# Chunked gated delta-rule attention followed by a soft mixture of experts

A Trainium2 kernel in raw Bass, and a series of changes to it. Each change is traced through the code, then its result is given.

Each engine has its own instruction stream inside `nc.Block()`, and semaphores alone order the streams. `attention` runs `NCH` = 16 chunks of 128 time steps with the four batches in two groups: the vector engine and gpsimd do the normalisation, the tensor engine fills PSUM banks, the scalar and vector engines read them out, and a state `R` is carried from chunk to chunk. It stores `x1` and the high and low fp16 parts of the normalised rows in DRAM, and a closing block clears its semaphores. `moe` then loops over `B` = 4 batches: logits go into `L`, a dispatch softmax and an MLP run in two halves `v` of the 1024 slots, and a combine softmax adds the result to `x1`. Buffers indexed by `p` alternate between even and odd tiles, and the waits on them name the count that belongs to their trip.

## The inputs

The reference program's inputs, by name, type and shape:

~~~text
L0_attn_x: float32 [4, 2048, 256]
L0_attn_Wq: float32 [256, 128]
L0_attn_bq: float32 [128]
L0_attn_Wk: float32 [256, 128]
L0_attn_bk: float32 [128]
L0_attn_Wv: float32 [256, 128]
L0_attn_bv: float32 [128]
L0_attn_Wa: float32 [256, 1]
L0_attn_ba: float32 [1]
L0_attn_Wb: float32 [256, 1]
L0_attn_bb: float32 [1]
L0_attn_Wg: float32 [256, 128]
L0_attn_bg: float32 [128]
L0_attn_Wo: float32 [128, 256]
L0_attn_bo: float32 [256]
L0_ffn_gamma_x: float32 [256]
L0_ffn_gamma_slot: float32 [256]
L0_ffn_slot_embeds: float32 [8, 128, 256]
L0_ffn_w1: float32 [256, 1024]
L0_ffn_w2: float32 [1024, 256]
~~~

## The kernel

This version passes the check below. Parts that the changes do not touch are left out, as marked.

~~~python
import math
from contextlib import ExitStack
import concourse.bass as bass
import numpy as np
from concourse import mybir
F32 = mybir.dt.float32
F16 = mybir.dt.float16
ALU = mybir.AluOpType
ACT = mybir.ActivationFunctionType
AX = mybir.AxisListType
P = 128
B = 4
T = 2048
D = 256
C = 128
KD = D // P
NCH = T // P
NG = 2
GB = B // NG
NL = 7
KVW = 2 * C + 2
LN_EPS = 1e-5
RMS_GUARD = 1e-24 / D
NORM_EPS2 = 1e-24
C_ID, C_MASK = 0, P
CONSTW = P * (1 + NL)
def constants():
    s, t = np.arange(P)[:, None], np.arange(P)[None, :]
    parts = [np.eye(P)]
    for l in range(NL):
        h = 1 << l
        m = (s // (2 * h) == t // (2 * h)) & (s // h % 2 == 0) & (t // h % 2 == 1)
        parts.append(m * (-1.0 if l == 0 else 1.0))
    return np.concatenate([np.asarray(p, np.float32) for p in parts], axis=1)
def attention(nc, io, x1_dram, X_dram, XT_dram):
    held = []
    with ExitStack() as ctx:
        def sb(name, shape, dt=F32):
            return ctx.enter_context(nc.sbuf_tensor(name, shape, dt))
        def per_group(name, shape, dt=F32):
            return [sb(f"{name}{g}", shape, dt) for g in range(NG)]
        def sem(name):
            held.append(ctx.enter_context(nc.semaphore("a_" + name)))
            return held[-1]
        def sems(name):
            return [sem(f"{name}{g}") for g in range(NG)]
        const = sb("a_const", [P, CONSTW])
        ident = const[:, C_ID:C_ID + P]
        ident16 = sb("a_ident16", [P, P], F16)
        wkv = sb("wkv", [P, KD, KVW])
# ... lines 51 to 53 left out
        bq = sb("bq", [P, 1])
        bg = sb("bg", [P, 1])
        bo = sb("bo", [P, D])
        neg_half = sb("a_neg_half", [P, GB])
        ln_eps = sb("a_ln_eps", [P, GB])
        zeros = sb("a_zeros", [P, P])
        table = sb("a_table", [P, 1])
        x = per_group("x", [P, GB, D])
        xres = per_group("xres", [P, GB, D])
        stats = per_group("stats", [P, GB, 6])
        mv = per_group("mv", [P, GB, 2])
        rstd = per_group("rstd", [P, GB])
        xn = per_group("xn", [P, GB, D])
# ... lines 67 to 81 left out
        M = per_group("M", [P, GB, P])
        moff = per_group("moff", [P, NL, GB, P])
        Z = per_group("Z", [P, GB, P])
        ZT = per_group("ZT", [P, GB, P])
        P1T = per_group("P1T", [P, GB, P])
        X0 = per_group("X0", [P, GB, C])
        S = per_group("S", [P, GB, C])
        R = per_group("R", [P, GB, C])
        U = per_group("U", [P, GB, C])
        UT = per_group("UT", [P, GB, P])
        PT = per_group("PT", [P, GB, P])
        OT = per_group("OT", [P, GB, P])
# ... lines 94 to 102 left out
        XT = per_group("XT", [P, 2, KD, GB, P], F16)
        bank = [[ctx.enter_context(nc.psum_tensor(f"a_bank{g}{n}", [P, 512], F32)) for n in range(4)]
                for g in range(NG)]
        def half(g, n, h=0):
            return bank[g][n][:, h * GB * P:(h + 1) * GB * P].rearrange("p (b t) -> p b t", b=GB)
# ... lines 108 to 115 left out
                "x_in x_read xres_ok stats_ok mv_ok rstd_a rstd_ok xn_ok xnT_ps xnT_ok kv_ps kv_ok qg_ps "
                "qg_ok ab_ok kn_ok krn_a krn_ok kh_ok abc_ps kT_ps kT_ok gam_ok gbc_ok scaled_ok khd_ok "
                "kk_ps M_ok z_half moff_ok ZT_ps ZT_ok P1T_ps P1T_ok Z_ps Z_ok kr_ps X0_ok S_ok "
                "U_ps U_ok R_ps R_ok UT_ps UT_ok sc_ps PT_ok OT_ps OT_ok y_ps x1_ok x1_out "
                "stats2_ok mv2_ok guard_ok var2_ok rvar_ok xf_ok Xh_ok Xl_ok XT_ps XT_ok X_out").split()]
        N_CONSTS = 13 * 16
        work = ExitStack()
        block = work.enter_context(nc.Block())
        @block.sync
        def _(sp):
            def bcast(v, n):
                return v.rearrange("(a n) -> a n", a=1).broadcast_to([P, n])
            for dst, src in (
                (const[:, :], io["const"]),
                (wkv[:, :, 0:C], io["L0_attn_Wk"].rearrange("(k p) n -> p k n", p=P)),
                (wkv[:, :, C:2 * C], io["L0_attn_Wv"].rearrange("(k p) n -> p k n", p=P)),
                (wkv[:, :, 2 * C:2 * C + 1], io["L0_attn_Wa"].rearrange("(k p) n -> p k n", p=P)),
                (wkv[:, :, 2 * C + 1:], io["L0_attn_Wb"].rearrange("(k p) n -> p k n", p=P)),
                (wqg[:, :, 0:C], io["L0_attn_Wq"].rearrange("(k p) n -> p k n", p=P)),
                (wqg[:, :, C:], io["L0_attn_Wg"].rearrange("(k p) n -> p k n", p=P)),
                (wo[:, :], io["L0_attn_Wo"]),
                (bkv[:, 0:C], bcast(io["L0_attn_bk"], C)),
                (bkv[:, C:2 * C], bcast(io["L0_attn_bv"], C)),
                (bkv[:, 2 * C:2 * C + 1], bcast(io["L0_attn_ba"], 1)),
                (bkv[:, 2 * C + 1:], bcast(io["L0_attn_bb"], 1)),
                (bo[:, :], bcast(io["L0_attn_bo"], D)),
            ):
                sp.dma_start(dst, src, allow_slow_non_contiguous=True).then_inc(consts_in, 16)
            def load(i, n):
                for g in range(NG):
                    sp.wait_ge(xn_ok[g], n)
                    sp.wait_ge(xres_ok[g], n)
                    sp.dma_start(x[g][:, :, :], io["L0_attn_x"][g * GB:(g + 1) * GB, bass.ds(i * P, P), :]
                                 .rearrange("b p d -> p b d")).then_inc(x_in[g], 16)
            def store_parts(i, n):
                for g in range(NG):
                    gb = slice(g * GB, (g + 1) * GB)
                    sp.wait_ge(Xh_ok[g], n)
                    sp.dma_start(X_dram[0, gb, bass.ds(i * P, P), :].rearrange("b p d -> p b d"),
                                 Xh[g][:, :, :]).then_inc(X_out[g], 16)
                    sp.wait_ge(Xl_ok[g], n)
                    sp.dma_start(X_dram[1, gb, bass.ds(i * P, P), :].rearrange("b p d -> p b d"),
                                 Xl[g][:, :, :]).then_inc(X_out[g], 16)
                    sp.wait_ge(consts_in, N_CONSTS)
                    sp.wait_ge(XT_ok[g], n)
                    sp.dma_start(XT_dram[:, :, gb, bass.ds(i * P, P)],
                                 XT[g][:, :, :, :, :].rearrange("p s k b t -> p (s k) b t")).then_inc(X_out[g], 16)
            load(0, 1)
            with sp.Fori(0, NCH - 1) as i:
                n = sp.snap(i + 1)
                load(n, i + 2)
                store_parts(i, n)
            store_parts(NCH - 1, NCH)
        @block.gpsimd
        def _(pool):
            pool.dma_start(bq[:, :], io["L0_attn_bq"].rearrange("(p n) -> p n", n=1),
                           allow_slow_non_contiguous=True).then_inc(cols_in, 16)
            pool.dma_start(bg[:, :], io["L0_attn_bg"].rearrange("(p n) -> p n", n=1),
                           allow_slow_non_contiguous=True).then_inc(cols_in, 16)
            pool.memset(ln_eps[:, :], LN_EPS)
            pool.memset(neg_half[:, :], -0.5).then_inc(pool_consts, 1)
            pool.wait_ge(pool_consts, 1)
            pool.wait_ge(consts_in, N_CONSTS)
            for g in range(NG):
                pool.sem_inc(xres_ok[g], 1)
            with pool.Fori(0, NCH) as i:
                n = pool.snap(i + 1)
                for g in range(NG):
                    pool.wait_ge(mv_ok[g], n)
                    pool.tensor_tensor(rstd[g][:, :], mv[g][:, :, 1], ln_eps[:, :], ALU.add).then_inc(rstd_a[g], 1)
                    pool.wait_ge(rstd_a[g], n)
                    pool.tensor_tensor(rstd[g][:, :], rstd[g][:, :], neg_half[:, :], ALU.pow).then_inc(rstd_ok[g], 1)
                for g in range(NG):
                    pool.wait_ge(x_in[g], 16 * n)
                    pool.wait_ge(x1_ok[g], n)
                    pool.tensor_tensor(xres[g][:, :, :], x[g][:, :, :],
                                       bo[:, :].rearrange("p (a d) -> p a d", a=1).broadcast_to([P, GB, D]),
                                       ALU.add).then_inc(xres_ok[g], 1)
                for g in range(NG):
                    pool.wait_ge(pool_consts, 1)
                    pool.wait_ge(kn_ok[g], n)
                    pool.tensor_scalar(krn[g][:, :], kn2[g][:, :], NORM_EPS2, None, ALU.max).then_inc(krn_a[g], 1)
                    pool.wait_ge(krn_a[g], n)
                    pool.tensor_tensor(krn[g][:, :], krn[g][:, :], neg_half[:, :], ALU.pow).then_inc(krn_ok[g], 1)
                for g in range(NG):
                    pool.wait_ge(gbc_ok[g], n)
                    pool.wait_ge(kT_ok[g], n)
                    pool.tensor_tensor(kTg[g][:, :, :], kT[g][:, :, :], gbc[g][:, :, :], ALU.mult)
                    pool.wait_ge(qg_ok[g], n)
                    pool.tensor_tensor(qTg[g][:, :, :], qT[g][:, :, :], gbc[g][:, :, :], ALU.mult)\
                        .then_inc(scaled_ok[g], 1)
                for g in range(NG):
                    pool.wait_ge(M_ok[g], n)
                    m0 = const[:, C_MASK:C_MASK + P].rearrange("p (a t) -> p a t", a=1).broadcast_to([P, GB, P])
                    pool.tensor_tensor(moff[g][:, 0], M[g][:, :, :], m0, ALU.mult).then_inc(z_half[g], 1)
                    pool.wait_ge(z_half[g], n)
                    pool.tensor_tensor(Z[g][:, :, :], moff[g][:, 0],
                                       ident.rearrange("p (a t) -> p a t", a=1).broadcast_to([P, GB, P]),
                                       ALU.add).then_inc(moff_ok[g], 1)
                for l in range(1, NL):
                    for g in range(NG):
                        ml = const[:, C_MASK + l * P:C_MASK + (l + 1) * P]
                        pool.tensor_tensor(moff[g][:, l], M[g][:, :, :],
                                           ml.rearrange("p (a t) -> p a t", a=1).broadcast_to([P, GB, P]),
                                           ALU.mult).then_inc(moff_ok[g], 1)
                for g in range(NG):
                    pool.wait_ge(var2_ok[g], n)
                    pool.tensor_tensor(rvar[g][:, :], var2[g][:, :], neg_half[:, :], ALU.pow).then_inc(rvar_ok[g], 1)
        @block.vector
        def _(dve):
            dve.wait_ge(consts_in, N_CONSTS)
            dve.tensor_copy(ident16[:, :], ident)
            dve.memset(zeros[:, :], 0.0).then_inc(dve_consts, 1)
            for g in range(NG):
                dve.memset(R[g][:, :, :], 0.0).then_inc(R_ok[g], 1)
            for g in range(NG):
                dve.sem_inc(xn_ok[g], 1)
                dve.sem_inc(x1_ok[g], 1)
            dve.wait_ge(dve_consts, 1)
            dve.wait_ge(consts_in, N_CONSTS)
            with dve.Fori(0, NCH) as i:
                n = dve.snap(i + 1)
                for g in range(NG):
                    dve.wait_ge(x_in[g], 16 * n)
                    for b in range(GB):
                        last = dve.bn_stats(stats[g][:, b, :], x[g][:, b, :])
                    last.then_inc(stats_ok[g], 1)
                    dve.wait_ge(dve_consts, 1)
                    dve.wait_ge(stats_ok[g], n)
                    for b in range(GB):
                        last = dve.bn_aggr(mv[g][:, b, :], stats[g][:, b, :])
                    last.then_inc(mv_ok[g], 1)
                for g in range(NG):
                    dve.wait_ge(rstd_ok[g], n)
                    for b in range(GB):
                        last = dve.tensor_scalar(xn[g][:, b, :], x[g][:, b, :], mv[g][:, b, 0:1],
                                                 rstd[g][:, b:b + 1], ALU.subtract, ALU.mult)
                    last.then_inc(xn_ok[g], 1)
                for g in range(NG):
                    dve.wait_ge(kv_ps[g], n)
                    for b in range(GB):
                        last = dve.tensor_tensor(kvab[g][:, b, :], bank[g][1 + b][:, 0:KVW], bkv[:, :], ALU.add)
                    last.then_inc(kv_ok[g], 1)
                for g in range(NG):
                    dve.wait_ge(krn_ok[g], n)
                    for b in range(GB):
                        last = dve.tensor_scalar(kh[g][:, b, :], kvab[g][:, b, 0:C], krn[g][:, b:b + 1], None,
                                                 ALU.mult)
                    last.then_inc(kh_ok[g], 1)
                for g in range(NG):
                    dve.wait_ge(abc_ps[g], n)
                    for b in range(GB):
                        last = dve.tensor_tensor_scan(gam[g][:, b, :], half(g, 0)[:, b, :], ident, 0.0,
                                                      ALU.mult, ALU.add)
                    last.then_inc(gam_ok[g], 1)
                    for b in range(GB):
                        last = dve.tensor_tensor_scan(gbc[g][:, b, :], half(g, 0)[:, b, :], zeros[:, :], 1.0,
                                                      ALU.mult, ALU.add)
                    last.then_inc(gbc_ok[g], 1)
                    dve.wait_ge(gam_ok[g], n)
                    for b in range(GB):
                        last = dve.tensor_scalar(khd[g][:, b, :], kh[g][:, b, :], gam[g][:, b, P - 1:P], None,
                                                 ALU.mult)
                    last.then_inc(khd_ok[g], 1)
                for g in range(NG):
                    dve.wait_ge(kk_ps[g], n)
                    for b in range(GB):
                        last = dve.scalar_tensor_tensor(M[g][:, b, :], half(g, 2)[:, b, :], ab[g][:, b, 1:2],
                                                        gam[g][:, b, :], ALU.mult, ALU.mult)
                    last.then_inc(M_ok[g], 1)
                for g in range(NG):
                    dve.wait_ge(kr_ps[g], n)
                    dve.tensor_tensor(X0[g][:, :, :], kvab[g][:, :, C:2 * C], half(g, 2, 0), ALU.subtract)\
                        .then_inc(X0_ok[g], 1)
                    dve.tensor_copy(S[g][:, :, :], half(g, 2, 1)).then_inc(S_ok[g], 1)
                for l in range(1, NL):
                    for g in range(NG):
                        dve.wait_ge(Z_ps[g], (NL - 1) * i + l)
# ... lines 294 to 316 left out
                for g in range(NG):
# ... lines 318 to 320 left out
                    last.then_inc(stats2_ok[g], 1)
                    dve.wait_ge(dve_consts, 1)
                    dve.wait_ge(stats2_ok[g], n)
                    for b in range(GB):
# ... lines 325 to 342 left out
        @block.scalar
        def _(act):
            act.wait_ge(cols_in, 32)
            for g in range(NG):
                act.sem_inc(x1_out[g], 16)
                act.sem_inc(X_out[g], 48)
            act.wait_ge(dve_consts, 1)
            act.activation(table[:, :], zeros[:, 0:1], ACT.Sigmoid)
            with act.Fori(0, NCH) as i:
                n = act.snap(i + 1)
                for g in range(NG):
                    act.wait_ge(xnT_ps[g], n)
                    act.copy(xnT[g][:, :, :, :].rearrange("p k b t -> p (k b t)"), bank[g][0][:, :])\
                        .then_inc(xnT_ok[g], 1)
                for g in range(NG):
                    act.wait_ge(kv_ok[g], n)
                    for b in range(GB):
                        last = act.activation(junk[g][:, b, :], kvab[g][:, b, 0:C], ACT.Square,
                                              accum_out=kn2[g][:, b:b + 1])
                    last.then_inc(kn_ok[g], 1)
                    act.activation(ab[g][:, :, :], kvab[g][:, :, 2 * C:], ACT.Sigmoid).then_inc(ab_ok[g], 1)
                for g in range(NG):
                    act.wait_ge(qg_ps[g], n)
                    act.activation(qT[g][:, :, :], half(g, 3, 0), ACT.Identity, bias=bq[:, 0:1])
                    act.activation(gateT[g][:, :, :], half(g, 3, 1), ACT.Sigmoid, bias=bg[:, 0:1])\
                        .then_inc(qg_ok[g], 1)
                for g in range(NG):
                    act.wait_ge(kT_ps[g], n)
                    act.copy(kT[g][:, :, :], half(g, 1)).then_inc(kT_ok[g], 1)
                for l in range(1, NL):
                    for g in range(NG):
                        act.wait_ge(ZT_ps[g], (NL - 1) * i + l)
                        act.copy(ZT[g][:, :, :], half(g, 3)).then_inc(ZT_ok[g], 1)
                    for g in range(NG):
                        act.wait_ge(P1T_ps[g], (NL - 1) * i + l)
                        act.copy(P1T[g][:, :, :], half(g, 0)).then_inc(P1T_ok[g], 1)
                for g in range(NG):
                    act.wait_ge(U_ps[g], n)
                    for b in range(GB):
                        last = act.activation(U[g][:, b, :], half(g, 3)[:, b, :], ACT.Identity,
                                              scale=ab[g][:, b, 1:2])
                    last.then_inc(U_ok[g], 1)
                for g in range(NG):
                    act.wait_ge(UT_ps[g], n)
                    act.copy(UT[g][:, :, :], half(g, 1)).then_inc(UT_ok[g], 1)
                for g in range(NG):
                    act.wait_ge(x1_ok[g], n + 1)
                    act.dma_start(x1_dram[g * GB:(g + 1) * GB, bass.ds(i * P, P), :].rearrange("b p d -> p b d"),
                                  x1[g][:, :, :]).then_inc(x1_out[g], 16)
                for g in range(NG):
                    act.wait_ge(xf_ok[g], n)
                    act.wait_ge(X_out[g], 48 * n)
                    act.copy(Xh[g][:, :, :], xf[g][:, :, :]).then_inc(Xh_ok[g], 1)
                for g in range(NG):
                    act.wait_ge(XT_ps[g], n)
                    act.copy(XT[g][:, :, :, :, :].rearrange("p s k b t -> p (s k b t)"),
                             bank[g][2][:, :].bitcast(F16)).then_inc(XT_ok[g], 1)
            for g in range(NG):
                act.wait_ge(x1_out[g], 16 * NCH + 16)
                act.wait_ge(X_out[g], 16 * 3 * NCH + 48)
        @block.tensor
        def _(pe):
            pe.wait_ge(consts_in, N_CONSTS)
            pe.wait_ge(dve_consts, 1)
            with pe.Fori(0, NCH) as i:
                n = pe.snap(i + 1)
# ... lines 409 to 416 left out
                for g in range(NG):
                    pe.wait_ge(xnT_ok[g], n)
                    pe.wait_ge(x1_ok[g], n)
                    for b in range(GB):
                        for k in range(KD):
                            last = pe.matmul(bank[g][1 + b][:, 0:KVW], xnT[g][:, k, b, :], wkv[:, k, :],
                                             start=(k == 0), stop=(k == KD - 1))
                    last.then_inc(kv_ps[g], 1)
                    for h in range(2):
                        for k in range(KD):
# ... lines 427 to 445 left out
                for g in range(NG):
# ... lines 447 to 451 left out
                    for b in range(GB):
                        last = pe.transpose(half(g, 2, 1)[:, b, :], R[g][:, b, :], ident)
                    last.then_inc(kr_ps[g], 1)
                for l in range(1, NL):
                    for g in range(NG):
# ... lines 457 to 517 left out
                        for k in range(KD):
                            for b in range(GB):
                                at = ((s * KD + k) * GB + b) * P
                                last = pe.transpose(bank16[:, at:at + P], part[g][:, b, k * P:(k + 1) * P],
                                                    ident16[:, :])
                    last.then_inc(XT_ps[g], 1)
        work.close()
        with nc.Block() as clearing:
            @clearing.gpsimd
            def _(pool):
                for s in held:
                    pool.sem_clear(s)
E_SLOTS = 1024
HID = 4 * D
NS = E_SLOTS // P
NT = T // P
HS = E_SLOTS // 2
QS = HS // P
NF = HID // P
XW = D + 1
XS = D + 2
WSCALE = 64.0
ESHIFT = 12 * math.log(2)
def moe(nc, io, x1_dram, X_dram, XT_dram, out):
    with ExitStack() as ctx:
        def sb(name, shape, dt=F32):
            return ctx.enter_context(nc.sbuf_tensor("m_" + name, shape, dt))
        def two(name, shape, dt=F32):
            return [sb(f"{name}{p}", shape, dt) for p in range(2)]
        def sem(name):
            return ctx.enter_context(nc.semaphore("m_" + name))
        def sems(name):
            return [sem(f"{name}{p}") for p in range(2)]
# ... lines 551 to 553 left out
        L = sb("L", [P, NT, E_SLOTS])
        X = sb("X", [P, 2, NT, XS], F16)
        XT = sb("XT", [P, 2 * KD, T], F16)
        seT = sb("seT", [P, 2, KD, E_SLOTS], F16)
        w1s = sb("w1s", [P, 2, KD, HID], F16)
        w2s = sb("w2s", [P, 2, NF, D], F16)
        gx = sb("gx", [P, D])
        gs = sb("gs", [P, D])
        gx_col = sb("gx_col", [P, KD])
        neg_half = sb("neg_half", [P, NS])
        table = sb("table", [P, 2])
        slots_in = L[:, 0:2, :].rearrange("p a n -> p (a n)").rearrange("p (e d) -> p e d", d=D)
        w1_in = L[:, 2:4, :].rearrange("p a n -> p (a n)").rearrange("p (k n) -> p k n", k=KD)
        w2_in = L[:, 4:6, :].rearrange("p a n -> p (a n)").rearrange("p (f n) -> p f n", f=NF)
        slots_n = L[:, 6:8, :].rearrange("p a n -> p (a n)").rearrange("p (e d) -> p e d", d=D)
        slots_g = L[:, 8:10, :].rearrange("p a n -> p (a n)").rearrange("p (e d) -> p e d", d=D)
        w1_g = L[:, 10:12, :].rearrange("p a n -> p (a n)").rearrange("p (k n) -> p k n", k=KD)
# ... lines 571 to 584 left out
        E = two("E", [P, HS])
# ... lines 586 to 602 left out
        wide = [ctx.enter_context(nc.psum_tensor(f"m_wide{n}", [P, 1024], F32)) for n in range(4)]
# ... lines 604 to 620 left out
        N_IN = 7 * 16
        HB = NT // 2
# ... lines 623 to 625 left out
        def _(sp):
            def bcast(v, n):
                return v.rearrange("(a n) -> a n", a=1).broadcast_to([P, n])
            for dst, src in (
                (ident[:, :], io["const"][:, C_ID:C_ID + P]),
                (slots_in, io["L0_ffn_slot_embeds"].rearrange("e p d -> p e d")),
                (w1_in, io["L0_ffn_w1"].rearrange("(k p) n -> p k n", p=P)),
                (w2_in, io["L0_ffn_w2"].rearrange("(f p) n -> p f n", p=P)),
                (gx[:, :], bcast(io["L0_ffn_gamma_x"], D)),
                (gs[:, :], bcast(io["L0_ffn_gamma_slot"], D)),
                (gx_col[:, :], io["L0_ffn_gamma_x"].rearrange("(k p) -> p k", p=P)),
            ):
                sp.dma_start(dst, src, allow_slow_non_contiguous=True).then_inc(in_ok, 16)
            for p in range(2):
                sp.sem_inc(o_out[p], 16)
            with sp.Fori(0, B) as b:
                nb = sp.snap(b + 1)
                sp.wait_ge(cT_ps, nb)
                sp.dma_start(XT[:, :, :], XT_dram[:, :, b, :]).then_inc(XT_in, 16)
                done = sp.snap(sp.to_reg(2 * b + 1))
                sp.wait_ge(in_ok, N_IN)
                sp.wait_ge(acc_ps, done)
                with sp.Fori(0, NT) as j:
                    for s in range(2):
                        sp.dma_start(X[:, s, bass.ds(j, 1), 0:D].rearrange("q a d -> q (a d)"),
                                     X_dram[s, b, bass.ds(j * P, P), :]).then_inc(X_in, 16)
                with sp.Fori(0, HB) as h:
                    n = sp.snap(b * HB + h + 1)
                    for p in range(2):
                        sp.wait_ge(o_ok[p], n)
                        sp.dma_start(x1t[p][:, :], x1_dram[b, bass.ds(h * 2 * P + p * P, P), :])\
                            .then_inc(x1_in[p], 16)
                    for p in range(2):
                        sp.wait_ge(o_ok[p], n + 1)
                        sp.dma_start(out[b, bass.ds(h * 2 * P + p * P, P), :], o[p][:, :]).then_inc(o_out[p], 16)
            for p in range(2):
                sp.wait_ge(o_out[p], 16 * B * HB + 16)
        @block.gpsimd
        def _(pool):
            pool.memset(neg_half[:, :], -0.5)
            pool.memset(zero16[:, :], 0.0)
            for s in range(2):
                pool.memset(X[:, s, :, D:], 1.0 - s)
            pool.memset(Ph[:, :, D:], WSCALE)
            pool.memset(Pl[:, :, D:], 0.0).then_inc(pc, 1)
            pool.wait_ge(pc, 1)
            pool.wait_ge(sq_ok, 1)
            pool.tensor_scalar(sn2g[:, :], sn2[:, :], NORM_EPS2, None, ALU.max).then_inc(sn_g, 1)
            pool.wait_ge(sn_g, 1)
            pool.tensor_tensor(srn[:, :], sn2g[:, :], neg_half[:, :], ALU.pow).then_inc(srn_ok, 1)
            with pool.Fori(0, 2 * B) as s:
                with pool.Fori(0, HB) as h:
                    for p in range(2):
                        n = pool.snap(pool.to_reg(s * HB + h + 1))
                        pool.wait_ge(pc, 1)
                        pool.wait_ge(E_ok[p], n)
                        pool.wait_ge(B_ps[p], n)
                        pool.tensor_copy(Eh[p][:, :], E[p][:, :]).then_inc(Eh_ok[p], 1)
                for f in range(NF):
                    n = pool.snap(pool.to_reg(s * (NF // 2) + f // 2 + 1))
                    pool.wait_ge(pc, 1)
                    pool.wait_ge(hf_ok[f % 2], n)
                    pool.tensor_copy(hh[:, f, :], hf[f % 2][:, :]).then_inc(hh_ok[f % 2], 1)
        @block.vector
        def _(dve):
            dve.wait_ge(in_ok, N_IN)
            dve.tensor_copy(ident16[:, :], ident[:, :])
            dve.tensor_tensor(gxs[:, :], gx[:, :], gs[:, :], ALU.mult).then_inc(gxs_ok, 1)
            dve.wait_ge(srn_ok, 1)
# ... lines 695 to 724 left out
            with dve.Fori(0, B) as b:
                nb = dve.snap(b + 1)
                dve.memset(cmax[:, :], -3.0e38).then_inc(cm_ok, 1)
                with dve.Fori(0, HB) as h:
                    m = dve.snap(b * HB + h)
                    for p in range(2):
                        dve.wait_ge(L_ok[p], m + 2)
                        dve.wait_ge(cm_ok, 2 * m + nb + p)
                        dve.tensor_tensor(cmax[:, :], cmax[:, :], L[:, bass.ds(2 * h + p, 1), :]
                                          .rearrange("q a n -> q (a n)"), ALU.max).then_inc(cm_ok, 1)
                        dve.tensor_reduce(rmax[:, bass.ds(2 * h + p, 1)], L[:, bass.ds(2 * h + p, 1), :]
                                          .rearrange("q a n -> q (a n)"), AX.X, ALU.max, negate=True)\
                            .then_inc(rm_ok, 1)
                dve.wait_ge(rm_ok, NT * nb)
                dve.tensor_scalar(nrm[:, :], rmax[:, :], ESHIFT, None, ALU.add).then_inc(A_dve, 1)
                dve.wait_ge(cT_ps, nb + 1)
                dve.tensor_reduce(mcol[:, :], wide[2][:, :].rearrange("q (e t) -> q e t", t=P), AX.X, ALU.max)\
                    .then_inc(mc_ok, 1)
                dve.wait_ge(mc_ok, nb)
                dve.tensor_scalar(mcs[:, :], mcol[:, :], ESHIFT, None, ALU.subtract).then_inc(mcs_ok, 1)
                with dve.Fori(0, 2) as v:
                    s = dve.snap(2 * b + v)
                    def shifted(h, p):
                        dve.wait_ge(El_ok[p], s * HB + h + 1)
                        dve.tensor_tensor(Dm[p][:, :],
                                          L[:, bass.ds(2 * h + p, 1), bass.ds(v * HS, HS)]
                                          .rearrange("q a n -> q (a n)"),
                                          Mb[:, bass.ds(v * HS, HS)], ALU.subtract).then_inc(D_ok[p], 1)
                    def low(h, p):
                        n = s * HB + h + 1
                        dve.wait_ge(Eh_ok[p], n)
                        dve.tensor_tensor(El[p][:, :], E[p][:, :], Eh[p][:, :], ALU.subtract).then_inc(El_ok[p], 1)
                    dve.wait_ge(Mb_ok, nb)
                    shifted(0, 0)
                    with dve.Fori(0, HB - 1) as h:
# ... lines 760 to 765 left out
                    low(HB - 1, 1)
                    dve.wait_ge(acc_ps, s + 2)
                    for q in range(QS):
                        last = dve.reciprocal(rden[:, q:q + 1], acc[q][:, D:D + 1])
# ... lines 770 to 777 left out
                    for f in range(NF):
                        dve.wait_ge(hh_ok[f % 2], s * (NF // 2) + f // 2 + 1)
                        dve.tensor_tensor(hl[:, f, :], hf[f % 2][:, :], hh[:, f, :], ALU.subtract)\
                            .then_inc(hl_ok[f % 2], 1)
# ... lines 782 to 787 left out
                def low_weights(h, p):
                    n = b * HB + h + 1
                    dve.wait_ge(Th_ok[p], n)
                    dve.tensor_tensor(Tl[p][:, :], tp[p][:, :], Th[p][:, :], ALU.subtract).then_inc(Tl_ok[p], 1)
                def finish(h, p):
                    n = b * HB + h + 1
                    dve.wait_ge(co_ps[p], n)
                    dve.reciprocal(cden[p][:, :], co[p][:, D:D + 1]).then_inc(cd_ok[p], 1)
                    dve.wait_ge(cd_ok[p], n)
                    dve.wait_ge(x1_in[p], 16 * n)
                    dve.wait_ge(o_out[p], 16 * n)
                    dve.scalar_tensor_tensor(o[p][:, :], co[p][:, 0:D], cden[p][:, 0:1], x1t[p][:, :],
                                             ALU.mult, ALU.add).then_inc(o_ok[p], 1)
# ... lines 801 to 810 left out
        def _(act):
            act.wait_ge(in_ok, N_IN)
            for e in range(NS):
                last = act.activation(junk[:, e, :], slots_in[:, e, :], ACT.Square, accum_out=sn2[:, e:e + 1])
# ... lines 815 to 823 left out
            with act.Fori(0, B) as b:
                nb = act.snap(b + 1)
                with act.Fori(0, HB) as h:
                    m = act.snap(b * HB + h + 1)
                    for p in range(2):
                        act.wait_ge(pc, 1)
                        act.wait_ge(lg_ps[p], m)
                        act.copy(L[:, bass.ds(2 * h + p, 1), :].rearrange("q a n -> q (a n)"), lg[p][:, :])\
                            .then_inc(L_ok[p], 1)
                act.wait_ge(Mb_ps, nb)
                act.copy(Mb[:, :], wide[3][:, :]).then_inc(Mb_ok, 1)
                with act.Fori(0, 2) as v:
                    s = act.snap(2 * b + v)
                    act.activation(table[:, 0:1], zero16[:, 0:1], ACT.Exp)
                    with act.Fori(0, HB) as h:
                        for p in range(2):
                            act.wait_ge(D_ok[p], s * HB + h + 1)
                            act.activation(E[p][:, :], Dm[p][:, :], ACT.Exp).then_inc(E_ok[p], 1)
                    act.wait_ge(sT_ps, s + 1)
                    act.copy(sTh[:, :, :].rearrange("q k n -> q (k n)"), wide[2][:, :]).then_inc(sTh_ok, 1)
                    for f in range(NF):
                        n = s * (NF // 2) + f // 2 + 1
                        act.wait_ge(up_ps[f % 2], n)
                        act.wait_ge(hl_ok[f % 2], n)
                        act.activation(hf[f % 2][:, :], up[f % 2], ACT.Gelu, scale=1.0 / WSCALE)\
                            .then_inc(hf_ok[f % 2], 1)
                    for q in range(QS):
                        act.wait_ge(pc, 1)
                        act.wait_ge(dn_ps[q % 2], s * (QS // 2) + q // 2 + 1)
                        act.copy(Ph[:, bass.ds(v * QS + q, 1), 0:D].rearrange("q a n -> q (a n)"), down[q % 2])\
                            .then_inc(Ph_ok[q % 2], 1)
                def weights(h, p):
                    n = act.snap(b * HB + h + 1)
                    act.wait_ge(pc, 1)
                    act.wait_ge(tp_ps[p], n)
                    act.activation(Ec[p][:, :], L[:, bass.ds(2 * h + p, 1), :].rearrange("q a n -> q (a n)"),
                                   ACT.Exp, bias=nrm[:, bass.ds(2 * h + p, 1)]).then_inc(Ec_ok[p], 1)
                def high(h, p):
                    n = b * HB + h + 1
                    act.wait_ge(tp_ps[p], n + 1)
                    act.copy(Th[p][:, :], tp[p][:, :]).then_inc(Th_ok[p], 1)
                act.wait_ge(A_dve, nb)
                act.activation(table[:, 1:2], zero16[:, 0:1], ACT.Exp)
                weights(0, 0)
                with act.Fori(0, HB - 1) as h:
                    weights(h, 1)
                    high(h, 0)
                    weights(h + 1, 0)
                    high(h, 1)
# ... lines 873 to 876 left out
        def _(pe):
            pe.wait_ge(pc, 1)
            pe.wait_ge(sll_ok, 1)
            for e in range(NS):
# ... lines 881 to 892 left out
                pe.sem_inc(tp_ps[p], 1)
            pe.sem_inc(cT_ps, 1)
            pe.sem_inc(acc_ps, 1)
            with pe.Fori(0, B) as b:
                nb = pe.snap(b + 1)
                pe.wait_ge(XT_in, 16 * nb)
                turned = pe.snap(pe.to_reg(HB * b + 1))
                pe.wait_ge(pc, 1)
                for p in range(2):
                    pe.wait_ge(Tl_ok[p], turned)
                with pe.Fori(0, HB) as h:
                    m = pe.snap(b * HB + h + 1)
                    for p in range(2):
                        pe.wait_ge(L_ok[p], m)
                        for j in range(2):
                            c = 0
# ... lines 909 to 915 left out
                        last.then_inc(lg_ps[p], 1)
                pe.wait_ge(cm_ok, (NT + 1) * nb)
                for p in range(2):
                    pe.wait_ge(o_ok[p], HB * b + 1)
                for e in range(NS):
                    last = pe.transpose(wide[2][:, e * P:(e + 1) * P], cmax[:, e * P:(e + 1) * P], ident[:, :])
                last.then_inc(cT_ps, 1)
                pe.wait_ge(mcs_ok, nb)
                for e in range(NS):
                    last = pe.transpose(wide[3][:, e * P:(e + 1) * P], mcs[:, e:e + 1].broadcast_to([P, P]),
                                        ident[:, :])
                last.then_inc(Mb_ps, 1)
                arrived = pe.snap(pe.to_reg(32 * NT * nb))
                pe.wait_ge(pc, 1)
                pe.wait_ge(X_in, arrived)
                with pe.Fori(0, 2) as v:
                    s = pe.snap(2 * b + v)
                    pe.wait_ge(sl_ok, s + 1)
                    for p in range(2):
                        pe.wait_ge(L_ok[p], HB * nb + 1)
                    for q in range(QS):
                        pe.matmul(acc[q], zero16[:, 0:P], zero16[:, :], start=True, stop=False)
                    with pe.Fori(0, HB) as h:
                        for p in range(2):
# ... lines 940 to 942 left out
                            for q in range(QS):
                                qs = slice(q * P, (q + 1) * P)
                                for e, sx in ((Eh, 0), (Eh, 1), (El, 0)):
                                    last = pe.matmul(acc[q], e[p][:, qs],
                                                     X[:, sx, bass.ds(j, 1), 0:XW].rearrange("q a n -> q (a n)"),
                                                     start=False, stop=False)
                            last.then_inc(B_ps[p], 1)
                    for q in range(QS):
                        last = pe.matmul(acc[q], zero16[:, 0:P], zero16[:, :], start=False, stop=True)
                    last.then_inc(acc_ps, 1)
                    pe.wait_ge(sl_ok, s + 2)
                    pe.wait_ge(Pl_ok[1], s * (QS // 2) + 1)
# ... lines 955 to 961 left out
                    for f in range(NF):
                        if f >= 2:
                            pe.wait_ge(hf_ok[f % 2], s * (NF // 2) + f // 2)
                        c = 0
                        for k in range(KD):
# ... lines 967 to 971 left out
                    for p in range(2):
                        pe.wait_ge(hl_ok[p], (s + 1) * (NF // 2) + 1)
                    hT = (hh, hl)
                    for q in range(QS):
# ... lines 976 to 984 left out
                def turn(h, p):
                    n = b * HB + h + 1
                    pe.wait_ge(Ec_ok[p], n)
                    pe.wait_ge(Tl_ok[p], n)
                    for e in range(NS):
                        last = pe.transpose(tp[p][:, e * P:(e + 1) * P], Ec[p][:, e * P:(e + 1) * P], ident[:, :])
                    last.then_inc(tp_ps[p], 1)
                def combine(h, p):
                    n = b * HB + h + 1
                    pe.wait_ge(Tl_ok[p], n + 1)
                    pe.wait_ge(o_ok[p], n)
                    c = 0
                    for e in range(NS):
                        es = slice(e * P, (e + 1) * P)
                        for a, pp in ((Th, Ph), (Th, Pl), (Tl, Ph)):
                            last = pe.matmul(co[p], a[p][:, es], pp[:, e, 0:XW], start=(c == 0),
                                             stop=(c == 3 * NS - 1))
                            c += 1
                    last.then_inc(co_ps[p], 1)
# ... lines 1004 to 1014 left out
def build(nc, io, out):
    with ExitStack() as ctx:
        x1_dram = nc.dram_tensor("x1_dram", (B, T, D), F32, kind="Internal").ap()
        X_dram = nc.dram_tensor("X_dram", (2, B, T, D), F16, kind="Internal").ap()
        XT_dram = nc.dram_tensor("XT_dram", (P, 2 * KD, B, T), F16, kind="Internal").ap()
        attention(nc, io, x1_dram, X_dram, XT_dram)
        moe(nc, io, x1_dram, X_dram, XT_dram, out)
_INS = ["L0_attn_x", "L0_attn_Wq", "L0_attn_bq", "L0_attn_Wk", "L0_attn_bk", "L0_attn_Wv", "L0_attn_bv",
        "L0_attn_Wa", "L0_attn_ba", "L0_attn_Wb", "L0_attn_bb", "L0_attn_Wg", "L0_attn_bg", "L0_attn_Wo",
        "L0_attn_bo", "L0_ffn_gamma_x", "L0_ffn_gamma_slot", "L0_ffn_slot_embeds", "L0_ffn_w1", "L0_ffn_w2"]
def kernel(**inputs):
# ... lines 1026 to 1031 left out
    for name in _INS + ["const"]:
        a = _np.ascontiguousarray(constants() if name == "const" else inputs[name])
        arrays[f"in_{name}_dram"] = a
        io[name] = nc.dram_tensor(f"in_{name}_dram", a.shape, _mybir.dt.from_np(a.dtype), kind="ExternalInput").ap()
    out = nc.dram_tensor("out_0_dram", (B, T, D), F32, kind="ExternalOutput").ap()
# ... lines 1037 to 1040 left out
~~~

## The check

Each version is built for the chip and then run in the instruction-level simulator with its race detector on. The run must end, and the outputs must be finite and agree with the reference within bounds. A version can fail by a data race (a PSUM bank conflict among them), a semaphore race, a deadlock, NaN or inf, wrong values, a read of memory that it has not written, or a refusal by the build. The simulator fills memory that was never written with NaN and refuses most reads of bytes that still belong to an earlier tile.

## Change 1, to the kernel above

~~~diff
--- before.py
+++ after.py
@@ -57,7 +57,6 @@
         neg_half = sb("a_neg_half", [P, GB])
         ln_eps = sb("a_ln_eps", [P, GB])
         zeros = sb("a_zeros", [P, P])
-        table = sb("a_table", [P, 1])
         x = per_group("x", [P, GB, D])
         xres = per_group("xres", [P, GB, D])
         stats = per_group("stats", [P, GB, 6])
@@ -346,8 +345,6 @@
             for g in range(NG):
                 act.sem_inc(x1_out[g], 16)
                 act.sem_inc(X_out[g], 48)
-            act.wait_ge(dve_consts, 1)
-            act.activation(table[:, :], zeros[:, 0:1], ACT.Sigmoid)
             with act.Fori(0, NCH) as i:
                 n = act.snap(i + 1)
                 for g in range(NG):
@@ -561,7 +558,6 @@
         gs = sb("gs", [P, D])
         gx_col = sb("gx_col", [P, KD])
         neg_half = sb("neg_half", [P, NS])
-        table = sb("table", [P, 2])
         slots_in = L[:, 0:2, :].rearrange("p a n -> p (a n)").rearrange("p (e d) -> p e d", d=D)
         w1_in = L[:, 2:4, :].rearrange("p a n -> p (a n)").rearrange("p (k n) -> p k n", k=KD)
         w2_in = L[:, 4:6, :].rearrange("p a n -> p (a n)").rearrange("p (f n) -> p f n", f=NF)
@@ -682,9 +678,8 @@
                         pool.wait_ge(B_ps[p], n)
                         pool.tensor_copy(Eh[p][:, :], E[p][:, :]).then_inc(Eh_ok[p], 1)
                 for f in range(NF):
-                    n = pool.snap(pool.to_reg(s * (NF // 2) + f // 2 + 1))
                     pool.wait_ge(pc, 1)
-                    pool.wait_ge(hf_ok[f % 2], n)
+                    pool.wait_ge(hf_ok[f % 2], s * (NF // 2) + f // 2 + 1)
                     pool.tensor_copy(hh[:, f, :], hf[f % 2][:, :]).then_inc(hh_ok[f % 2], 1)
         @block.vector
         def _(dve):
@@ -834,7 +829,6 @@
                 act.copy(Mb[:, :], wide[3][:, :]).then_inc(Mb_ok, 1)
                 with act.Fori(0, 2) as v:
                     s = act.snap(2 * b + v)
-                    act.activation(table[:, 0:1], zero16[:, 0:1], ACT.Exp)
                     with act.Fori(0, HB) as h:
                         for p in range(2):
                             act.wait_ge(D_ok[p], s * HB + h + 1)
@@ -863,7 +857,6 @@
                     act.wait_ge(tp_ps[p], n + 1)
                     act.copy(Th[p][:, :], tp[p][:, :]).then_inc(Th_ok[p], 1)
                 act.wait_ge(A_dve, nb)
-                act.activation(table[:, 1:2], zero16[:, 0:1], ACT.Exp)
                 weights(0, 0)
                 with act.Fori(0, HB - 1) as h:
                     weights(h, 1)
~~~

The change drops the `table` buffers and their warm-up activations, with the `dve_consts` wait before one, and passes gpsimd's `hf_ok` count directly as an expression instead of through a snapped register. Two things are to be checked: whether the scalar engine's remaining reads are ordered without the `dve_consts` wait, and whether each `hf_ok` wait still gets the count belonging to its `s` and `f`.

The deleted `act.activation(table[:, :], zeros[:, 0:1], ACT.Sigmoid)` read `zeros`, and the `dve_consts` wait ordered that read after the memset. The loop's operands have their own semaphores: `bank[g][0]` follows `xnT_ps[g]`, `kvab` follows `kv_ok[g]`, and `bq` and `bg` follow `act.wait_ge(cols_in, 32)`, two DMAs of 16, which stays. In `moe` the deleted `ACT.Exp` calls wrote only `table` and raised nothing; `E` keeps `D_ok[p]` and `weights(0, 0)` keeps `A_dve`. The Trainium skill's page "ScalarE: Activation LUTs" says the compiler puts a table load before every activation that needs one, so no result depended on the warm-ups.

In the `hf_ok` wait, `f` is a Python integer and `s` the loop variable, constant through the unrolled `f` loop. `s * (NF // 2) + f // 2 + 1` runs from 1 to 4 at `s` = 0 and from 29 to 32 at `s` = 7. The scalar engine raises each parity four times per `s`, 32 in all. The kernel already waits on such an expression in `act.wait_ge(ZT_ps[g], (NL - 1) * i + l)`. Each wait therefore names its own Gelu.

Verdict: it passes the check.

Result: the version passed the check.

## Change 2, on top of change 1

~~~diff
--- before.py
+++ after.py
@@ -155,7 +155,6 @@
                     sp.wait_ge(Xl_ok[g], n)
                     sp.dma_start(X_dram[1, gb, bass.ds(i * P, P), :].rearrange("b p d -> p b d"),
                                  Xl[g][:, :, :]).then_inc(X_out[g], 16)
-                    sp.wait_ge(consts_in, N_CONSTS)
                     sp.wait_ge(XT_ok[g], n)
                     sp.dma_start(XT_dram[:, :, gb, bass.ds(i * P, P)],
                                  XT[g][:, :, :, :, :].rearrange("p s k b t -> p (s k) b t")).then_inc(X_out[g], 16)
@@ -239,30 +238,29 @@
                     for b in range(GB):
                         last = dve.bn_stats(stats[g][:, b, :], x[g][:, b, :])
                     last.then_inc(stats_ok[g], 1)
-                    dve.wait_ge(dve_consts, 1)
-                    dve.wait_ge(stats_ok[g], n)
+                    dve.wait_ge(stats_ok[g], i + 1)
                     for b in range(GB):
                         last = dve.bn_aggr(mv[g][:, b, :], stats[g][:, b, :])
                     last.then_inc(mv_ok[g], 1)
                 for g in range(NG):
-                    dve.wait_ge(rstd_ok[g], n)
+                    dve.wait_ge(rstd_ok[g], i + 1)
                     for b in range(GB):
                         last = dve.tensor_scalar(xn[g][:, b, :], x[g][:, b, :], mv[g][:, b, 0:1],
                                                  rstd[g][:, b:b + 1], ALU.subtract, ALU.mult)
                     last.then_inc(xn_ok[g], 1)
                 for g in range(NG):
-                    dve.wait_ge(kv_ps[g], n)
+                    dve.wait_ge(kv_ps[g], i + 1)
                     for b in range(GB):
                         last = dve.tensor_tensor(kvab[g][:, b, :], bank[g][1 + b][:, 0:KVW], bkv[:, :], ALU.add)
                     last.then_inc(kv_ok[g], 1)
                 for g in range(NG):
-                    dve.wait_ge(krn_ok[g], n)
+                    dve.wait_ge(krn_ok[g], i + 1)
                     for b in range(GB):
                         last = dve.tensor_scalar(kh[g][:, b, :], kvab[g][:, b, 0:C], krn[g][:, b:b + 1], None,
                                                  ALU.mult)
                     last.then_inc(kh_ok[g], 1)
                 for g in range(NG):
-                    dve.wait_ge(abc_ps[g], n)
+                    dve.wait_ge(abc_ps[g], i + 1)
                     for b in range(GB):
                         last = dve.tensor_tensor_scan(gam[g][:, b, :], half(g, 0)[:, b, :], ident, 0.0,
                                                       ALU.mult, ALU.add)
@@ -271,19 +269,19 @@
                         last = dve.tensor_tensor_scan(gbc[g][:, b, :], half(g, 0)[:, b, :], zeros[:, :], 1.0,
                                                       ALU.mult, ALU.add)
                     last.then_inc(gbc_ok[g], 1)
-                    dve.wait_ge(gam_ok[g], n)
+                    dve.wait_ge(gam_ok[g], i + 1)
                     for b in range(GB):
                         last = dve.tensor_scalar(khd[g][:, b, :], kh[g][:, b, :], gam[g][:, b, P - 1:P], None,
                                                  ALU.mult)
                     last.then_inc(khd_ok[g], 1)
                 for g in range(NG):
-                    dve.wait_ge(kk_ps[g], n)
+                    dve.wait_ge(kk_ps[g], i + 1)
                     for b in range(GB):
                         last = dve.scalar_tensor_tensor(M[g][:, b, :], half(g, 2)[:, b, :], ab[g][:, b, 1:2],
                                                         gam[g][:, b, :], ALU.mult, ALU.mult)
                     last.then_inc(M_ok[g], 1)
                 for g in range(NG):
-                    dve.wait_ge(kr_ps[g], n)
+                    dve.wait_ge(kr_ps[g], i + 1)
                     dve.tensor_tensor(X0[g][:, :, :], kvab[g][:, :, C:2 * C], half(g, 2, 0), ALU.subtract)\
                         .then_inc(X0_ok[g], 1)
                     dve.tensor_copy(S[g][:, :, :], half(g, 2, 1)).then_inc(S_ok[g], 1)
@@ -638,13 +636,10 @@
                 nb = sp.snap(b + 1)
                 sp.wait_ge(cT_ps, nb)
                 sp.dma_start(XT[:, :, :], XT_dram[:, :, b, :]).then_inc(XT_in, 16)
-                done = sp.snap(sp.to_reg(2 * b + 1))
-                sp.wait_ge(in_ok, N_IN)
-                sp.wait_ge(acc_ps, done)
-                with sp.Fori(0, NT) as j:
-                    for s in range(2):
-                        sp.dma_start(X[:, s, bass.ds(j, 1), 0:D].rearrange("q a d -> q (a d)"),
-                                     X_dram[s, b, bass.ds(j * P, P), :]).then_inc(X_in, 16)
+                sp.wait_ge(acc_ps, 2 * b + 1)
+                for s in range(2):
+                    sp.dma_start(X[:, s, :, 0:D], X_dram[s, b].rearrange("(j p) d -> p j d", p=P))\
+                        .then_inc(X_in, 16)
                 with sp.Fori(0, HB) as h:
                     n = sp.snap(b * HB + h + 1)
                     for p in range(2):
@@ -672,7 +667,7 @@
             with pool.Fori(0, 2 * B) as s:
                 with pool.Fori(0, HB) as h:
                     for p in range(2):
-                        n = pool.snap(pool.to_reg(s * HB + h + 1))
+                        n = pool.snap(s * HB + h + 1)
                         pool.wait_ge(pc, 1)
                         pool.wait_ge(E_ok[p], n)
                         pool.wait_ge(B_ps[p], n)
@@ -889,10 +884,8 @@
             with pe.Fori(0, B) as b:
                 nb = pe.snap(b + 1)
                 pe.wait_ge(XT_in, 16 * nb)
-                turned = pe.snap(pe.to_reg(HB * b + 1))
-                pe.wait_ge(pc, 1)
                 for p in range(2):
-                    pe.wait_ge(Tl_ok[p], turned)
+                    pe.wait_ge(Tl_ok[p], HB * b + 1)
                 with pe.Fori(0, HB) as h:
                     m = pe.snap(b * HB + h + 1)
                     for p in range(2):
@@ -918,9 +911,7 @@
                     last = pe.transpose(wide[3][:, e * P:(e + 1) * P], mcs[:, e:e + 1].broadcast_to([P, P]),
                                         ident[:, :])
                 last.then_inc(Mb_ps, 1)
-                arrived = pe.snap(pe.to_reg(32 * NT * nb))
-                pe.wait_ge(pc, 1)
-                pe.wait_ge(X_in, arrived)
+                pe.wait_ge(X_in, 32 * nb)
                 with pe.Fori(0, 2) as v:
                     s = pe.snap(2 * b + v)
                     pe.wait_ge(sl_ok, s + 1)
~~~

The change drops several repeated waits, writes many wait counts as direct expressions, and loads `X` with two whole-tensor DMAs per batch instead of a loop of small ones. Two things are to be checked: whether `X_in` at `32 * nb` means all of `X[:, s, :, 0:D]` has landed in the former layout, and whether each rewritten wait still orders what the old one did.

Per batch the sync engine issues two DMAs, each adding 16 to `X_in`, so `nb` batches total exactly `32 * nb`. The Trainium skill's page "DMA: Bandwidth & Descriptors" warns that a later DMA sharing a semaphore can fill an earlier count. Here the next pair waits for `acc_ps` at `2 * b + 1`; `pe.sem_inc(acc_ps, 1)` gives 1 and each batch adds 2, after the tensor engine has passed its `X_in` wait and read `X`. No later increment mixes in, and no live `X` is overwritten. `rearrange("(j p) d -> p j d", p=P)` sends row `j * P + p` to partition `p`, block `j`, as the loop did.

Of the dropped waits, `dve_consts` and `pc` were already passed before the loops on the same engines, and neither count falls there. `consts_in` and `in_ok` count opening loads into other buffers; `XT_ok[g]` and `acc_ps` guard the buffers moved. `i + 1` equals the snapped `n`, so `stats_ok[g]` still separates `bn_stats` from `bn_aggr`, and `HB * b + 1` equals `turned`. Every order is kept.

Verdict: it passes the check.

Result: the version passed the check.

## Change 3, on top of change 2

~~~diff
--- before.py
+++ after.py
@@ -33,15 +33,13 @@
         parts.append(m * (-1.0 if l == 0 else 1.0))
     return np.concatenate([np.asarray(p, np.float32) for p in parts], axis=1)
 def attention(nc, io, x1_dram, X_dram, XT_dram):
-    held = []
     with ExitStack() as ctx:
         def sb(name, shape, dt=F32):
             return ctx.enter_context(nc.sbuf_tensor(name, shape, dt))
         def per_group(name, shape, dt=F32):
             return [sb(f"{name}{g}", shape, dt) for g in range(NG)]
         def sem(name):
-            held.append(ctx.enter_context(nc.semaphore("a_" + name)))
-            return held[-1]
+            return ctx.enter_context(nc.semaphore("a_" + name))
         def sems(name):
             return [sem(f"{name}{g}") for g in range(NG)]
         const = sb("a_const", [P, CONSTW])
@@ -118,8 +116,7 @@
                 "U_ps U_ok R_ps R_ok UT_ps UT_ok sc_ps PT_ok OT_ps OT_ok y_ps x1_ok x1_out "
                 "stats2_ok mv2_ok guard_ok var2_ok rvar_ok xf_ok Xh_ok Xl_ok XT_ps XT_ok X_out").split()]
         N_CONSTS = 13 * 16
-        work = ExitStack()
-        block = work.enter_context(nc.Block())
+        block = ctx.enter_context(nc.Block())
         @block.sync
         def _(sp):
             def bcast(v, n):
@@ -221,11 +218,12 @@
                     pool.tensor_tensor(rvar[g][:, :], var2[g][:, :], neg_half[:, :], ALU.pow).then_inc(rvar_ok[g], 1)
         @block.vector
         def _(dve):
+            dve.memset(zeros[:, :], 0.0)
             dve.wait_ge(consts_in, N_CONSTS)
             dve.tensor_copy(ident16[:, :], ident)
-            dve.memset(zeros[:, :], 0.0).then_inc(dve_consts, 1)
             for g in range(NG):
                 dve.memset(R[g][:, :, :], 0.0).then_inc(R_ok[g], 1)
+            dve.memset(zeros[:, 0:1], 0.0).then_inc(dve_consts, 1)
             for g in range(NG):
                 dve.sem_inc(xn_ok[g], 1)
                 dve.sem_inc(x1_ok[g], 1)
@@ -238,29 +236,30 @@
                     for b in range(GB):
                         last = dve.bn_stats(stats[g][:, b, :], x[g][:, b, :])
                     last.then_inc(stats_ok[g], 1)
-                    dve.wait_ge(stats_ok[g], i + 1)
+                    dve.wait_ge(dve_consts, 1)
+                    dve.wait_ge(stats_ok[g], n)
                     for b in range(GB):
                         last = dve.bn_aggr(mv[g][:, b, :], stats[g][:, b, :])
                     last.then_inc(mv_ok[g], 1)
                 for g in range(NG):
-                    dve.wait_ge(rstd_ok[g], i + 1)
+                    dve.wait_ge(rstd_ok[g], n)
                     for b in range(GB):
                         last = dve.tensor_scalar(xn[g][:, b, :], x[g][:, b, :], mv[g][:, b, 0:1],
                                                  rstd[g][:, b:b + 1], ALU.subtract, ALU.mult)
                     last.then_inc(xn_ok[g], 1)
                 for g in range(NG):
-                    dve.wait_ge(kv_ps[g], i + 1)
+                    dve.wait_ge(kv_ps[g], n)
                     for b in range(GB):
                         last = dve.tensor_tensor(kvab[g][:, b, :], bank[g][1 + b][:, 0:KVW], bkv[:, :], ALU.add)
                     last.then_inc(kv_ok[g], 1)
                 for g in range(NG):
-                    dve.wait_ge(krn_ok[g], i + 1)
+                    dve.wait_ge(krn_ok[g], n)
                     for b in range(GB):
                         last = dve.tensor_scalar(kh[g][:, b, :], kvab[g][:, b, 0:C], krn[g][:, b:b + 1], None,
                                                  ALU.mult)
                     last.then_inc(kh_ok[g], 1)
                 for g in range(NG):
-                    dve.wait_ge(abc_ps[g], i + 1)
+                    dve.wait_ge(abc_ps[g], n)
                     for b in range(GB):
                         last = dve.tensor_tensor_scan(gam[g][:, b, :], half(g, 0)[:, b, :], ident, 0.0,
                                                       ALU.mult, ALU.add)
@@ -269,19 +268,19 @@
                         last = dve.tensor_tensor_scan(gbc[g][:, b, :], half(g, 0)[:, b, :], zeros[:, :], 1.0,
                                                       ALU.mult, ALU.add)
                     last.then_inc(gbc_ok[g], 1)
-                    dve.wait_ge(gam_ok[g], i + 1)
+                    dve.wait_ge(gam_ok[g], n)
                     for b in range(GB):
                         last = dve.tensor_scalar(khd[g][:, b, :], kh[g][:, b, :], gam[g][:, b, P - 1:P], None,
                                                  ALU.mult)
                     last.then_inc(khd_ok[g], 1)
                 for g in range(NG):
-                    dve.wait_ge(kk_ps[g], i + 1)
+                    dve.wait_ge(kk_ps[g], n)
                     for b in range(GB):
                         last = dve.scalar_tensor_tensor(M[g][:, b, :], half(g, 2)[:, b, :], ab[g][:, b, 1:2],
                                                         gam[g][:, b, :], ALU.mult, ALU.mult)
                     last.then_inc(M_ok[g], 1)
                 for g in range(NG):
-                    dve.wait_ge(kr_ps[g], i + 1)
+                    dve.wait_ge(kr_ps[g], n)
                     dve.tensor_tensor(X0[g][:, :, :], kvab[g][:, :, C:2 * C], half(g, 2, 0), ALU.subtract)\
                         .then_inc(X0_ok[g], 1)
                     dve.tensor_copy(S[g][:, :, :], half(g, 2, 1)).then_inc(S_ok[g], 1)
@@ -516,12 +515,6 @@
                                 last = pe.transpose(bank16[:, at:at + P], part[g][:, b, k * P:(k + 1) * P],
                                                     ident16[:, :])
                     last.then_inc(XT_ps[g], 1)
-        work.close()
-        with nc.Block() as clearing:
-            @clearing.gpsimd
-            def _(pool):
-                for s in held:
-                    pool.sem_clear(s)
 E_SLOTS = 1024
 HID = 4 * D
 NS = E_SLOTS // P
~~~

The change removes the closing block that clears `attention`'s semaphores, reorders the vector engine's opening memsets around `dve_consts`, and restores `n` in its loop's waits. Two things are to be checked: whether `dve_consts` at 1 implies that `zeros` and `ident16` are completely written, and whether every semaphore `moe` allocates starts at the value its waits assume.

The vector engine now issues `dve.memset(zeros[:, :], 0.0)` with no `then_inc`, waits for `consts_in`, copies `ident16`, clears the two `R` buffers, and issues `dve.memset(zeros[:, 0:1], 0.0).then_inc(dve_consts, 1)`. Both memsets write column 0 of `zeros`, one element on each of 128 partitions. The only wait between them counts the sync engine's 13 loads; the `R_ok` increments are not waited for there. No semaphore therefore shows that the first write has finished when the second begins, and the race detector finds two unordered writes to `zeros`. A chip would not be harmed by this pair, since both store 0.0 and column 0 holds 0.0 in either order.

Without `pool.sem_clear(s)`, the counters of `attention` keep their totals: `x1_out[g]` ends at `16 * NCH + 16` = 272. A semaphore handed on at that value would not start at the value that `moe`'s waits assume, which would be a second fault. It would lie in `moe`, behind all of `attention`, while the two memsets stand at the head of the vector engine's stream, so the race is met first.

Verdict: it fails with a data race.

Result: the version failed with a data race.

~~~text
RaceCondition: Single-core race (core 0)
WRITE(a_zeros) without proper synchronization with prior op WRITE(a_zeros) which is DVE instruction #1, but this WRITE is only synchronized with DVE instructions through #0.
Prior Instruction I-227 : DVE Memset out=[dt.float32@a_zeros_set:[[128, 128], [1, 128]]] mode=Const constant=0 
Current Instruction I-232 : DVE Memset out=[dt.float32@a_zeros_set:[[128, 128], [1, 1]]] mode=Const constant=0  update:S[a_dve_consts]++1
~~~
